# A change to a kernel

A Trainium2 kernel in raw Bass. Each change is traced through the code before it is run; then its result is given, and at the end why.

## The inputs

The reference program's inputs, by name, type and shape:

~~~text
L0_attn_a_x: float32 [2, 2048, 128]
L0_attn_a_Wq: float32 [128, 128]
L0_attn_a_bq: float32 [128]
L0_attn_a_Wk: float32 [128, 128]
L0_attn_a_bk: float32 [128]
L0_attn_a_Wv: float32 [128, 128]
L0_attn_a_bv: float32 [128]
L0_attn_a_Wo: float32 [128, 128]
L0_attn_a_bo: float32 [128]
L0_attn_b_W_up: float32 [128, 128]
L0_attn_b_W_v: float32 [128, 128]
L0_attn_b_W_proj: float32 [128, 128]
L0_attn_b_identity: float32 [128]
L0_attn_b_W_scan_raw: float32 [128, 128]
L0_ffn_Wg: float32 [128, 16]
L0_ffn_w1: float32 [16, 128, 512]
L0_ffn_w2: float32 [16, 512, 128]
~~~

## The kernel

This version passes the check below. Parts that the changes do not touch are left out, as marked.

~~~python
import concourse.bass as bass
from concourse import mybir
from contextlib import ExitStack
fp32 = mybir.dt.float32
bf16 = mybir.dt.bfloat16
i32 = mybir.dt.int32
ALU = mybir.AluOpType
ACT = mybir.ActivationFunctionType
AX = mybir.AxisListType
P = 128
B, T, D = 2, 2048, 128
N = B * T
H = 16
HD = D // H
NT = N // P
# ... lines 16 to 22 stand in the diff
    def then(self, instruction):
        self.n += 1
# ... lines 25 to 34 left out
def finish_stats(nc, steps, st, tmp, mean, var):
# ... lines 36 to 43 left out
    steps.then(nc.vector.scalar_tensor_tensor(out=var, in0=dd, scalar=0.25, in1=m2, op0=ALU.mult, op1=ALU.add))
def project(nc, c, x, Wq, bq, Wk, bk, Wv, bv, Wo, bo, Wscan, q_parts, k_parts):
    CH = 512
    NCH = N // CH
    TC = CH // P
    NB = NT // B
    with ExitStack() as cx:
        def sb(name, shape, dt=fp32):
            return cx.enter_context(nc.sbuf_tensor(name, shape, dt))
        def ps(name, shape=(P, CH)):
            return cx.enter_context(nc.psum_tensor(name, list(shape), fp32))
        sem = stage_semaphores(nc, cx, "project_")
# ... lines 56 to 75 left out
        w_loaded, b_loaded, made = sem("w_loaded"), sem("b_loaded"), sem("made")
# ... lines 77 to 88 left out
        def _(sp):
            for ch in range(NCH):
                sp.dma_start(c.X[:, ch * TC:(ch + 1) * TC, :], x_t[:, ch * TC:(ch + 1) * TC, :])\
                  .then_inc(x_loaded[ch // (NCH // B)], 16)
# ... lines 93 to 106 left out
            for k in range(4):
                sp.wait_ge(stored[k], 32 + 32 * (NCH // 4))
        @block.gpsimd
        def _(pool):
            for t, value in ((c.ident, 0.0), (c.ident_b, 0.0), (c.causal, 0.0), (c.select, 0.0),
                             (ones, 1.0)):
                nc.gpsimd.memset(t[:], value).then_inc(made, 1)
            pool.wait_ge(made, 5)
            for m in (c.ident, c.ident_b):
                nc.gpsimd.affine_select(out=m[:], in_=m[:], compare_op=ALU.not_equal, fill=1.0, base=0,
                                        pattern=[[-1, P]], channel_multiplier=1).then_inc(made, 1)
            def hide(rows, kind, half, base):
                step = 1 if kind else -1
                nc.gpsimd.affine_select(out=c.causal[rows, kind, half, :], in_=c.causal[rows, kind, half, :],
                                        compare_op=ALU.is_ge, fill=MASKED, base=step * -base, pattern=[[step, P]],
                                        channel_multiplier=-step).then_inc(made, 1)
# ... lines 123 to 125 left out
            pool.wait_ge(made, 11)
            nc.gpsimd.memset(c.causal[0:P // 2], 0.0).then_inc(made, 1)
            pool.wait_ge(made, 12)
# ... lines 129 to 131 left out
            for g in range(4):
                pool.wait_ge(made, 16 + g)
# ... lines 134 to 155 left out
        def _(dve):
            dve.sem_inc(v_done, 2)
            steps = Steps(dve, stat_steps)
# ... lines 159 to 198 left out
            nc.vector.tensor_copy(c.S[:, 1, :], psT[0][:, 0:D]).then_inc(norm_dve, 1)
            dve.wait_ge(norm_dve, 3)
        @block.scalar
        def _(act):
# ... lines 203 to 214 left out
            with act.Fori(0, NCH // 4) as it:
                for k in range(4):
# ... lines 217 to 219 left out
                    nc.scalar.activation(xnT[u][:], psT[u][:], ACT.Copy).then_inc(xT_copied, 1)
# ... lines 221 to 229 left out
        def _(pe):
# ... lines 231 to 235 left out
            pe.wait_ge(made, 7)
# ... lines 237 to 263 left out
            pe.wait_ge(xT_copied, NCH + 2)
            nc.tensor.transpose(psT[0][:, 0:D], c.S[:, 0, :], c.ident[:]).then_inc(norm_pe, 1)
def constants(nc, cx, c):
    def sb(name, shape, dt=fp32):
        return cx.enter_context(nc.sbuf_tensor(name, shape, dt))
    c.ident = sb("ident", [P, P])
    c.ident_b = sb("ident_b", [P, P], bf16)
    c.X = sb("X", [P, NT, D])
    c.S = sb("S_pair", [P, 2, D])
def attention_tensors(nc, cx, c):
    def sb(name, shape, dt=fp32):
        return cx.enter_context(nc.sbuf_tensor(name, shape, dt))
# ... lines 276 to 282 left out
def attend(nc, c, q_parts, k_parts, max_dram):
    NH = B * H
    NQ = T // P
    G = 4
# ... lines 287 to 294 left out
    GP = G // 2
    DIAGONALS = ((4,), (2, 2), (1, 1, 2), (1, 1, 1, 1))
    STEPS, MAXES = [], []
    for g in range(G):
        kts, diagonal_kts = list(range(4 * g)), list(range(4 * g, 4 * g + 4))
        tiles = [(i, ck) for ck in range(g) for i in range(4 * g, 4 * g + 4)]
        diagonal_tiles = [(i, g) for i in range(4 * g + 3, 4 * g - 1, -1)]
        for count in DIAGONALS[g]:
            for own, below, order in ((kts, diagonal_kts, STEPS), (tiles, diagonal_tiles, MAXES)):
                batch = [own.pop(0) for _ in range(4 - count)] + [below.pop(0) for _ in range(count)]
                order += [(g, kt) for kt in batch] if order is STEPS else batch
    NS = len(STEPS)
    NBATCH = NS // 4
    MIDDLE = 2
    GROUP_END = {g: sum(4 * f + 4 for f in range(g + 1)) // 4 - 1 for g in range(G)}
# ... lines 310 to 317 stand in the diff
    with ExitStack() as cx:
        def sb(name, shape, dt=fp32):
            return cx.enter_context(nc.sbuf_tensor(name, shape, dt))
        def ps(name, shape=(P, 512), dt=fp32):
            return cx.enter_context(nc.psum_tensor(name, list(shape), dt))
        sem = stage_semaphores(nc, cx, "attend_")
# ... lines 324 to 331 left out
        max_rows = [sb(f"max_rows{f}", [NQ, P], bf16) for f in range(2)]
        O_sb = [sb(f"O_sb{u}", [P, QW]) for u in range(2)]
# ... lines 334 to 344 stand in the diff
        ps_misc = ps("ps_misc")
        comb3 = ps_misc[:, 0:NQ * VW].rearrange("p (i w) -> p i w", w=VW)
        comb5 = ps_misc[:, 0:NQ * VW].rearrange("p (g o t w) -> p g o t w", g=GP, o=2, w=VW)
        newton_ps = ps_misc[:, 256:512]
# ... lines 349 to 352 left out
        ones_loaded, made, v_staged = sem("ones_loaded"), sem("made"), sem("v_staged")
        max_scored, max_reduced = sem("max_scored"), sem("max_reduced")
        neg_max_steps = sem("neg_max_steps")
        rows_in_psum = sem("rows_in_psum")
# ... lines 357 to 363 stand in the diff
            section(0, 0, 0, 0, True, True)
            with engine.Fori(0, (NH - 2) // UNROLL) as it:
                for u in range(1, UNROLL + 1):
                    section(it * UNROLL + u, it * 2 + u // R, u % R, u % 2, True, True)
            section(NH - 1, (NH - 1) // R, (NH - 1) % R, (NH - 1) % 2, True, False)
# ... lines 369 to 372 left out
        def preceding(j, r):
            return (j - 1, R - 1) if r == 0 else (j, r - 1)
# ... lines 375 to 387 stand in the diff
                rows, cols = bass.ds(s % H * HD, HD), bass.ds(s // H * T, T)
                for stack, parts, order in ((Q[r], q_parts, (0, 0, 0, 1, 1, 2)), (K[r], k_parts, (0, 1, 2, 0, 1, 0))):
                    for row, a in enumerate(order):
                        sp.dma_start(stack[p * HALF + row * HD:p * HALF + (row + 1) * HD, :], parts[a, rows, cols])\
                          .then_inc(stacks_loaded[r], 16)
            def place_max_rows(s, j, r, p, f):
                if f:
                    sp.wait_ge(misc_read, reads(s, "rows1") + 1)
                else:
                    sp.wait_ge(misc_read, reads(s - 1, "rows0") + 1)
# ... lines 398 to 402 left out
            def section(s, j, r, p):
                place_max_rows(s, j, r, p, 1)
                if not isinstance(s, int) or s < NH - 2:
                    sp.wait_ge(scored, s * NS)
# ... lines 407 to 411 left out
            sp.wait_ge(made, FILLED)
# ... lines 413 to 419 left out
            with sp.Fori(0, (NH - 2) // UNROLL - 1) as it:
                for u in range(1, UNROLL + 1):
                    section(it * UNROLL + u, it * 2 + u // R, u % R, u % 2)
            for s in range(NH - 1 - UNROLL, NH):
                section(s, s // R, s % R, s % 2)
        @block.gpsimd
        def _(pool):
            n = 0
            for t, value in [(t, 0.0) for t in Vp] + [(t, LEAST) for t in chunk_max] + [(probs0, 0.0), (ones_row, 1.0)]:
                nc.gpsimd.memset(t[:], value).then_inc(made, 1)
                n += 1
# ... lines 431 to 438 stand in the diff
            def section(s, j, r, p, exp, nxt):
                if nxt:
                    h, b = (s + 1) % H, (s + 1) // H
# ... lines 442 to 452 stand in the diff
            dve.sem_inc(max_reduced, AHEAD)
            dve.wait_ge(made, MADE)
            def negate_maxima(s, r, f):
                half = neg_max_b[r][:, f]
                nc.vector.tensor_reduce(neg_max[r][:, f, :], chunk_max[r][:, f * NQ // 2:(f + 1) * NQ // 2, :],
                                        axis=AX.X, op=ALU.max, negate=True).then_inc(neg_max_steps, 1)
# ... lines 459 to 463 left out
            def normalise(s):
                dve.wait_ge(combined, s * GP)
                nc.vector.reciprocal(inv[:], comb3[:, :, HD]).then_inc(inv_done, 1)
                dve.wait_ge(inv_done, s)
# ... lines 468 to 478 stand in the diff
                for k, (i, ck) in enumerate(MAXES if nxt else []):
                    dve.wait_ge(max_scored, (s + 1) * NS + (k + 1))
                    scores, out = ps_max[(k + r1) % R], chunk_max[r1][:, i, ck:ck + 1]
                    w = QW if ck < i // 4 else (i % 4 + 1) * P
                    nc.vector.tensor_reduce(out, scores[:, 0:w], axis=AX.X, op=ALU.max).then_inc(max_reduced, 1)
# ... lines 484 to 499 stand in the diff
        @block.scalar
        def _(act):
            act.wait_ge(made, FILLED)
            def copy_rows(s, j, r, f):
                act.wait_ge(rows_in_psum, s * 2 + (f + 1))
                wait(act, max_rows_stored[f], s * 16)
                nc.scalar.activation(max_rows[f][:], rows_ps, ACT.Copy).then_inc(misc_read, 1)
            def copy_groups(s, gp):
                batches = s * NBATCH + (GROUP_END[2 * gp + 1] + 1)
                act.wait_ge(pv_done, batches)
                wait(act, combined, s * GP + (gp - 1))
# ... lines 511 to 517 stand in the diff
                    wait(act, pv_done, s * NBATCH + (1 - NBATCH if n == 0 else n - 3 if n <= 3 else n - 2))
                    for q in range(4):
                        k = 4 * n + q
                        g, kt = STEPS[k]
                        q0 = max(0, kt - 4 * g) * P
# ... lines 523 to 537 stand in the diff
                            copy_groups(s - 1, GP - 1)
                    if n == GROUP_END[1] + 1:
                        copy_groups(s, 0)
            sections(act, section)
            copy_groups(NH - 1, GP - 1)
        @block.tensor
        def _(pe):
            pe.wait_ge(made, MADE)
# ... lines 546 to 578 left out
            def scores(s, j, r, p, k, exp, nxt):
                j1, r1 = following(j, r)
                diagonal = STEPS[k][1] >= 4 * STEPS[k][0]
                if exp:
# ... lines 583 to 588 left out
                    wait(pe, exp_done, s * NS + (k - 2))
                if nxt:
                    if k == 0:
                        pe.wait_ge(stacks_loaded[r1], j1 * 192 + 192)
                    pe.wait_ge(max_reduced, (s + 1) * NS + (AHEAD + k - 2))
# ... lines 594 to 602 left out
            def products(s, r, n):
                pe.wait_ge(exp_done, s * NS + 4 * (n + 1))
# ... lines 605 to 608 left out
                first, last_batch = (any(STEPS[4 * n + q][1] == kt for q in range(4)) for kt in (0, 4 * g + 3))
                if first and not odd:
                    wait(pe, o_copied, s * GP + g // 2)
                cols = slice(0, 32) if odd else slice(VW, VW + 32)
                for q in range(4):
                    kt = STEPS[4 * n + q][1]
                    q0 = max(0, kt - 4 * g) * P if n else 0
                    src = probs[:, n % 3 * 4 + q, q0:] if n else probs0[:, q, :]
# ... lines 617 to 639 stand in the diff
                    misc("rows1")
                    turn_rows(s, r, 1)
                    if not first:
# ... lines 643 to 674 stand in the diff
    with ExitStack() as cx:
        sem = stage_semaphores(nc, cx, "project_out_")
# ... lines 677 to 682 left out
        def _(pe):
# ... lines 684 to 704 left out
        def _(act):
            for ch in range(NCH):
# ... lines 707 to 709 left out
                nc.scalar.activation(aT[ch % 2][:], psT[ch % 2][:], ACT.Copy).then_inc(aT_copied, 1)
        @block.vector
        def _(dve):
            for ch in range(NCH):
                dve.wait_ge(y_in_psum, ch + 1)
# ... lines 715 to 725 stand in the diff
    S2 = CAP // P
    FT = F // P
    JH = J // 2
    HALF_STEPS = 15
    with ExitStack() as cx:
        def sb(n, shape, dt=fp32):
            return cx.enter_context(nc.sbuf_tensor(f"{name}_{n}", shape, dt))
        def ps(n, shape):
            return cx.enter_context(nc.psum_tensor(f"{name}_{n}", shape, fp32))
        sem = stage_semaphores(nc, cx, f"{name}_")
        X = c.X
        Wg_sb = sb("Wg", [P, E_])
# ... lines 738 to 751 left out
        earlier = [sb(f"earlier{h}", [P, E_, (h + 1) * JH]) for h in range(2)]
# ... lines 753 to 759 left out
        w1_sb = sb("w1", [P, E_, F])
        w2_sb = sb("w2", [P, E_, FT, D])
# ... lines 762 to 767 left out
        psH = [ps(f"psH{u}", [P, 1024]) for u in range(2)]
# ... lines 769 to 771 left out
        wg_loaded, made, blanked, blank_made = (sem(n) for n in ("wg_loaded", "made", "blanked", "blank_made"))
        stats, steps_done, std_done = sem("stats"), sem("steps"), sem("std_done")
        xs_in_psum, xsT_copied, logits_in_psum = (sem(n) for n in ("xs_in_psum", "xsT_copied", "logits_in_psum"))
        xs_ready, rows_copied, exp_done, counts_in_psum, counted = (
            sem(n) for n in ("xs_ready", "rows_copied", "exp_done", "counts_in_psum", "counted"))
        slots_ready, scattered = sem("slots_ready"), sem("scattered")
        w_loaded, d_loaded = sem("w_loaded"), sem("d_loaded")
# ... lines 779 to 784 stand in the diff
            sp.dma_start(Wg_sb[:], Wg).then_inc(wg_loaded, 16)
            for e in range(0, E_, 2):
                sp.dma_start(w1_sb[:, e:e + 2, :], w1[e:e + 2, :, :].rearrange("e m f -> m e f")).then_inc(w_loaded, 16)
                sp.dma_start(w2_sb[:, e:e + 2, :, :].rearrange("p e f m -> p (e f) m"),
                             w2[e:e + 2, :, :].rearrange("e (f p) m -> p (e f) m", p=P)).then_inc(w_loaded, 16)
                if e == 0:
                    sp.wait_ge(blank_made, 2)
                    sp.dma_start(dispatched[0:N, :].rearrange("(p j) w -> p j w", j=J), blank[:]).then_inc(blanked, 16)
                    sp.dma_start(routed[0:N, :].rearrange("(p j) w -> p j w", j=J), blank[:, :, 0:D])\
                      .then_inc(blanked, 16)
            sp.wait_ge(scattered, 16 * J)
            for e in range(0, E_, 2):
                if e:
                    sp.wait_ge(d_loaded, e // 2 * 16)
                sp.dma_start(d_sb[:, e * S2:(e + 2) * S2, :],
                             dispatched[e * CAP:(e + 2) * CAP, :].rearrange("(s p) w -> p s w", p=P)).then_inc(d_loaded, 16)
        @block.gpsimd
        def _(pool):
            nc.gpsimd.memset(blank[:], 0.0).then_inc(blank_made, 1)
            for t in restart:
                nc.gpsimd.memset(t[:], 1.0).then_inc(made, 1)
            nc.gpsimd.memset(up_to[:], 1.0).then_inc(made, 1)
            nc.gpsimd.memset(ones[:], 1.0).then_inc(made, 1)
            nc.gpsimd.memset(onehot[:, 0, :], 0.0).then_inc(made, 1)
            nc.gpsimd.iota(weight[:], pattern=[[0, J], [-1, E_]], base=E_, channel_multiplier=0,
# ... lines 810 to 815 stand in the diff
                           allow_small_or_imprecise_dtypes=True).then_inc(blank_made, 1)
            for t in restart:
                nc.gpsimd.memset(t[:, :, 0:1], 0.0).then_inc(made, 1)
            nc.gpsimd.affine_select(out=up_to[:], in_=up_to[:], compare_op=ALU.is_ge, fill=0.0, base=0,
                                    pattern=[[1, P]], channel_multiplier=-1).then_inc(made, 1)
            pool.wait_ge(blanked, 32)
            for half in range(2):
                pool.wait_ge(rows_copied, (half + 1) * NCH // 2)
                pool.wait_ge(slots_ready, 3 * (half + 1))
                for j in range(half * JH, (half + 1) * JH):
                    pool.indirect_dma_start(dispatched, bass.IndirectOffsetOnAxis(ap=slot_i[:, j:j + 1], axis=0),
# ... lines 827 to 836 left out
        def _(dve):
            steps = Steps(dve, steps_done)
            for j in range(J):
                nc.vector.bn_stats(st[:, j:j + 1, :], X[:, j:j + 1, :]).then_inc(stats, 1)
# ... lines 841 to 844 left out
            def normalise(half):
                for ch in range(half * NCH // 2, (half + 1) * NCH // 2):
# ... lines 847 to 849 left out
                    for i in range(TC):
                        j = ch * TC + i
                        nc.vector.tensor_scalar(xs[ch % 4][:, i, :], X[:, j, :], mean[:, j:j + 1], rstd[:, j:j + 1],
                                                ALU.subtract, ALU.mult).then_inc(xs_ready, 1)
            def route(half):
                tiles = slice(half * JH, (half + 1) * JH)
                per_token = [P, JH, E_]
                dve.wait_ge(logits_in_psum, (half + 1) * NCH // 2)
# ... lines 858 to 860 left out
                nc.vector.tensor_tensor(expd[:, tiles], logits[half], best_b, ALU.subtract).then_inc(slots_ready, 1)
# ... lines 862 to 878 left out
                steps.then(nc.vector.tensor_scalar(first_slot, rank[:, tiles], -float(CAP), float(E_ * CAP - 1), ALU.mult,
                                                   ALU.add))
                steps.then(nc.vector.tensor_tensor(slot, first_slot, loc1, ALU.add))
                steps.then(nc.vector.tensor_tensor(diff, slot, trash, ALU.subtract))
                steps.then(nc.vector.tensor_tensor(slot, diff, valid, ALU.mult))
                steps.then(nc.vector.tensor_tensor(dest, slot, trash, ALU.add))
                nc.vector.tensor_copy(slot_i[:, tiles], dest).then_inc(slots_ready, 1)
                nc.vector.tensor_copy(rows[:, tiles, D], token[:, tiles])
                dve.wait_ge(exp_done, half + 1)
                steps.then(nc.vector.tensor_reduce(total, work[:, tiles], axis=AX.X, op=ALU.add))
                nc.vector.reciprocal(rows[:, tiles, D + 1], total).then_inc(slots_ready, 1)
                assert steps.n == 5 + (half + 1) * HALF_STEPS
            dve.wait_ge(made, 10)
            normalise(0)
# ... lines 893 to 898 stand in the diff
                if e >= 2:
                    dve.wait_ge(y_sent[u], e // 2 * 32)
                nc.vector.tensor_copy(to_row[u][:], d_sb[:, e * S2:(e + 1) * S2, D]).then_inc(ids_done, 1)
                dve.wait_ge(h_in_psum, e * 2 + 2)
                nc.vector.tensor_scalar(hT[u][:, FT // 2:, :].rearrange("p f s -> p (f s)"), psH[u][:, F:], 0.0, None,
                                        ALU.max).then_inc(h_dve, 1)
                dve.wait_ge(y_in_psum, e + 1)
                for s in range(S2):
                    nc.vector.tensor_scalar(y[u][:, s, :], psY[u][:, s * D:(s + 1) * D],
                                            d_sb[:, e * S2 + s, D + 1:D + 2], None, ALU.mult).then_inc(y_done, 1)
        @block.scalar
        def _(act):
            act.wait_ge(steps_done, 4)
            nc.scalar.activation(std[:], var[:], ACT.Sqrt).then_inc(std_done, 1)
            def copy_tokens(ch):
# ... lines 914 to 916 left out
                nc.scalar.activation(xsT[ch % 2][:], psH[ch % 2][:, 0:TC * P], ACT.Copy).then_inc(xsT_copied, 1)
                nc.scalar.activation(rows[:, ch * TC:(ch + 1) * TC, 0:D], xs[ch % 4][:], ACT.Copy)\
                  .then_inc(rows_copied, 1)
            def copy_totals(half):
                tiles = slice(half * JH, (half + 1) * JH)
                act.wait_ge(counts_in_psum, 2 * (half + 1))
                nc.scalar.activation(totals[half][:].rearrange("p e j -> p j e"),
                                     psD[0][:, 0:(half + 1) * JH * E_].rearrange("p (j e) -> p j e", e=E_),
                                     ACT.Copy).then_inc(counted, 1)
                act.wait_ge(slots_ready, 3 * half + 1)
                act.wait_ge(steps_done, 5 + half * HALF_STEPS + 4)
                nc.scalar.activation(work[:, tiles], expd[:, tiles], ACT.Exp).then_inc(exp_done, 1)
            for ch in range(NCH):
                copy_tokens(ch)
# ... lines 931 to 936 stand in the diff
                    act.wait_ge(h_in_psum, e * 2 - 2)
                nc.scalar.activation(dT[e % 2][:], psD[e % 2][:, 0:CAP], ACT.Copy).then_inc(d_copied, 1)
            copy_rows(0)
            copy_rows(1)
            for e in range(E_):
# ... lines 942 to 944 left out
                nc.scalar.activation(hT[e % 2][:, 0:FT // 2, :].rearrange("p f s -> p (f s)"), psH[e % 2][:, 0:F],
# ... lines 946 to 950 left out
        def _(pe):
            pe.wait_ge(wg_loaded, 16)
            def turn_tokens(ch):
                pe.wait_ge(xs_ready, (ch + 1) * TC)
                if ch >= 2:
                    pe.wait_ge(xsT_copied, ch - 1)
# ... lines 957 to 959 left out
            def gate(ch):
                pe.wait_ge(xsT_copied, ch + 1)
                half, first = ch // (NCH // 2), ch % (NCH // 2) * TC
# ... lines 963 to 973 left out
            pe.wait_ge(made, 10)
            turn_tokens(0)
            for ch in range(NCH):
                if ch + 1 < NCH:
                    turn_tokens(ch + 1)
                gate(ch)
                if ch == NCH - 3:
# ... lines 981 to 986 stand in the diff
                    pe.wait_ge(d_copied, e - 1)
                for s in range(S2):
                    last = nc.tensor.transpose(psD[e % 2][:, s * P:(s + 1) * P], d_sb[:, e * S2 + s, 0:D], c.ident[:])
                last.then_inc(d_in_psum, 1)
            def up(e):
# ... lines 992 to 995 left out
                for f in range(FT):
                    last = nc.tensor.matmul(psH[e % 2][:, f * CAP:(f + 1) * CAP], w1_sb[:, e, f * P:(f + 1) * P],
# ... lines 998 to 1022 left out
SC = 4
CW = N // SC // P
SHIFTS = [1 << k for k in range(T.bit_length() - 1)]
RMS_EPS = 1e-8
def scan_tensors(nc, cx, c):
    def sb(name, shape, dt=fp32):
        return cx.enter_context(nc.sbuf_tensor(name, shape, dt))
# ... lines 1030 to 1039 left out
def scan_inputs(nc, c, routed, W_up, W_v, W_proj, identity):
    with ExitStack() as cx:
        def sb(name, shape, dt=fp32):
            return cx.enter_context(nc.sbuf_tensor(name, shape, dt))
        def ps(name):
            return cx.enter_context(nc.psum_tensor(name, [P, CW * P], fp32))
        sem = stage_semaphores(nc, cx, "scan_inputs_")
# ... lines 1047 to 1062 left out
        def _(sp):
            for ch in range(SC):
                sp.dma_start(c.L[ch][:], token_rows(routed, ch)).then_inc(loaded[ch], 16)
# ... lines 1066 to 1071 left out
        def _(pool):
            for ch in range(SC):
                pool.wait_ge(loaded[ch], 16)
                nc.gpsimd.tensor_tensor(c.X2[:, ch], c.X2[:, ch], c.L[ch][:], ALU.add).then_inc(summed, 1)
        @block.vector
        def _(dve):
# ... lines 1078 to 1080 left out
            tiles = c.X
            for ch in range(SC):
                dve.wait_ge(summed, ch + 1)
                for j in range(CW):
                    i = ch * CW + j
                    nc.vector.bn_stats(st[:, i:i + 1, :], tiles[:, i:i + 1, :]).then_inc(stats, 1)
# ... lines 1087 to 1108 left out
        def _(act):
# ... lines 1110 to 1123 left out
        def _(pe):
# ... lines 1125 to 1148 left out
def scan(nc, c):
    LA, LW, CE = LANES, W_LANE, CW * D
    NS = len(SHIFTS)
    G = NS * SC
# ... lines 1153 to 1156 left out
    with ExitStack() as cx:
        def sb(name, shape, dt=fp32):
            return cx.enter_context(nc.sbuf_tensor(name, shape, dt))
        def ps(name, width):
            return cx.enter_context(nc.psum_tensor(name, [P, width], fp32))
        sem = stage_semaphores(nc, cx, "scan_")
# ... lines 1163 to 1194 left out
        def wait(engine, semaphore, value):
            if not isinstance(value, int) or value > 0:
                engine.wait_ge(semaphore, value)
# ... lines 1198 to 1200 left out
        def _(sp):
            def shift_in(ch, shift):
                left, own = c.L[ch], c.q[:, ch]
                first = ch % (SC // B) == 0
# ... lines 1205 to 1233 left out
        def _(pool):
# ... lines 1235 to 1243 left out
        def _(dve):
# ... lines 1245 to 1289 left out
        def _(act):
# ... lines 1291 to 1337 left out
        def _(pe):
            def section(g, s, ch, head):
# ... lines 1340 to 1374 left out
                if reached(g, 2):
                    pe.wait_ge(weighed, g * 2 - 2)
                    wait(pe, zT_copied, (g - 2) * 2)
# ... lines 1378 to 1386 left out
                if reached(g, 2):
                    wait(pe, x_new, g - 2)
# ... lines 1389 to 1392 left out
                if head:
                    for half in range(2):
                        wait(pe, weighed, g * 2 + (half - 1))
# ... lines 1396 to 1401 left out
def scan_outputs(nc, c):
    with ExitStack() as cx:
        def ps(name):
            return cx.enter_context(nc.psum_tensor(name, [P, CW * P], fp32))
        sem = stage_semaphores(nc, cx, "scan_outputs_")
# ... lines 1407 to 1412 left out
        def _(pool):
            for ch in range(SC):
                if ch >= 2:
                    pool.wait_ge(gT_in_psum, ch - 1)
                nc.gpsimd.tensor_tensor(c.U[ch % 2][:], c.q[:, ch], c.v2[:, ch], ALU.mult).then_inc(gated, 1)
        @block.tensor
        def _(pe):
# ... lines 1420 to 1434 left out
        def _(act):
            for ch in range(SC):
# ... lines 1437 to 1439 left out
                nc.scalar.activation(c.UT[ch % 2][:], psT[ch % 2][:], ACT.Copy).then_inc(gT_copied, 1)
        @block.vector
        def _(dve):
            for ch in range(SC):
                dve.wait_ge(y_in_psum, ch + 1)
                nc.vector.tensor_tensor(c.X2[:, ch].rearrange("p j d -> p (j d)"), psY[ch % 2][:],
                                        c.X2[:, ch].rearrange("p j d -> p (j d)"), ALU.add).then_inc(y_done, 1)
            dve.wait_ge(y_done, SC)
def final_sum(nc, c, routed, out):
    with ExitStack() as cx:
        r_sb = [cx.enter_context(nc.sbuf_tensor(f"r_last{ch}", [P, CW, D], fp32)) for ch in range(SC)]
        sem = stage_semaphores(nc, cx, "final_sum_")
# ... lines 1452 to 1455 left out
        def _(sp):
            for ch in range(SC):
                sp.dma_start(r_sb[ch][:], token_rows(routed, ch)).then_inc(loaded[ch], 16)
# ... lines 1459 to 1463 left out
        def _(dve):
# ... lines 1465 to 1468 left out
def hybrid_layer(nc, x, Wq, bq, Wk, bk, Wv, bv, Wo, bo, W_up, W_v, W_proj, identity, W_scan_raw, Wg, w1, w2, out):
# ... lines 1470 to 1472 left out
    dispatched = [nc.dram_tensor(f"dispatched{k}", [2 * N, ROW], fp32).ap() for k in range(2)]
    routed = [nc.dram_tensor(f"routed{k}", [2 * N, D], fp32).ap() for k in range(2)]
    class Shared:
        pass
    c = Shared()
    with ExitStack() as cx:
        constants(nc, cx, c)
        with ExitStack() as cx_attention:
            attention_tensors(nc, cx_attention, c)
# ... lines 1482 to 1494 stand in the diff
        "L0_attn_b_W_scan_raw", "L0_ffn_Wg", "L0_ffn_w1", "L0_ffn_w2"]
def kernel(**inputs):
# ... lines 1497 to 1512 left out
~~~

## The check

Each version is built for the chip and then run in the instruction-level simulator with its race detector on. The run must end, and the outputs must be finite and agree with the reference within bounds. A version can fail by a data race, a semaphore race, a deadlock, NaN or inf, wrong values, a read of memory that it has not written, or a refusal by the build. The simulator fills memory that was never written with NaN and refuses most reads of bytes that still belong to an earlier tile.

## Change 1, to the kernel above

~~~diff
--- before.py
+++ after.py
@@ -16,7 +16,10 @@
 EPS = 1e-5
 MASKED = -1e30
 LEAST = -3e38
-NEWTON = (15 / 8, -10 / 8, 3 / 8)
+SPREAD = (3.4445, -4.7750, 2.0315)
+SETTLE = (15 / 8, -10 / 8, 3 / 8)
+POLAR = [SPREAD] * 14 + [SETTLE] * 3
+POLAR_LEAD = POLAR_LAST = 5
 class Steps:
     def __init__(self, engine, semaphore, base=0):
         self.engine, self.semaphore, self.base, self.n = engine, semaphore, base, 0
@@ -310,8 +313,11 @@
     AHEAD = 16 * NS
     FILLED, MADE = 2 * R + 2, 3 * R + 3
     FIRST_MAXES = 12
-    TURN_SECOND, COMBINE_LAST, TURN_FIRST, COMBINE_FIRST = 2, 12, 20, 24
-    NEWTON_A, NEWTON_AA, NEWTON_X = 8, 16, 32
+    TURN_SECOND, TURN_FIRST = 2, 20
+    COMBINE_LAST, COMBINE_FIRST = (11, 16), (28, 32)
+    LEAD, LEAD_STEP = [("A", 0), ("AA", 3), ("X", 6)], 8
+    LAST, LAST_STEP = [("A", 0), ("AA", 1), ("X", 3)], 4
+    assert set(POLAR[:POLAR_LEAD + POLAR_LAST]) == {SPREAD}
     assert len(set(MAXES)) == NS and all(i < NQ // 2 for i, ck in MAXES[:FIRST_MAXES])
     assert all((kt >= 4 * g) == (ck == i // 4) and (kt < 4 * g or kt - 4 * g == 3 - i % 4)
                for (g, kt), (i, ck) in zip(STEPS, MAXES))
@@ -334,11 +340,9 @@
         inv = sb("inv", [P, NQ])
         ones_row = sb("ones_row", [2, T], bf16)
         A = sb("A_newton", [P, D])
-        A_b = sb("A_b", [P, D])
         Z = sb("Z_newton", [P, D])
         Y = sb("Y_newton", [P, D])
         a_ident = sb("a_ident", [P, D])
-        b_tile = sb("b_tile", [P, D])
         ps_max = [ps(f"ps_max{u}") for u in range(R)]
         ps_s = [ps(f"ps_s{u}") for u in range(R)]
         ps_o = ps("ps_o")
@@ -357,7 +361,7 @@
         scored, exp_done, pv_done, o_copied = sem("scored"), sem("exp_done"), sem("pv_done"), sem("o_copied")
         combined, inv_done = sem("combined"), sem("inv_done")
         misc_read = sem("misc_read")
-        newton_mm, newton_pool = sem("newton_mm"), sem("newton_pool")
+        polar_mm, polar_z = sem("polar_mm"), sem("polar_z")
         block = cx.enter_context(nc.Block())
         def sections(engine, section):
             section(-1, -1, 2, 1, False, True)
@@ -375,13 +379,22 @@
         def wait(engine, semaphore, value):
             if not isinstance(value, int) or value > 0:
                 engine.wait_ge(semaphore, value)
+        LEAD_AT = {LEAD_STEP * i + at: (i, name) for i in range(POLAR_LEAD) for name, at in LEAD}
+        LEAD_EVENTS = [f"{name}{i}" for k, (i, name) in sorted(LEAD_AT.items())]
+        LEAD_EVENTS.insert(sum(k <= TURN_FIRST for k in LEAD_AT), "rows0")
+        LEAD_READS = len(LEAD_EVENTS)
+        LAST_AT = {COMBINE_LAST[1] + 2 + LAST_STEP * i + at: (i, name) for i in range(POLAR_LAST) for name, at in LAST}
+        LAST_EVENTS = [f"{name}{i}" for k, (i, name) in sorted(LAST_AT.items())]
+        assert len(LEAD_AT) == 3 * POLAR_LEAD and len(LAST_AT) == 3 * POLAR_LAST and max(LAST_AT) < NS
         def reads(s, name, nxt=True):
             if not isinstance(s, int) or s > 0:
-                order = ["rows1", "A", "comb", "Y", "rows0", "X", "end"]
+                order = ["rows1", "comb", "rows0", "end"]
                 if not nxt:
-                    order.remove("rows0")
-                return s * 6 + order.index(name)
-            return ["rows0 of head 0", "rows1", "A", "Y", "rows0", "X", "end"].index(name) if s == 0 else 0
+                    order = ["rows1", "comb"] + LAST_EVENTS + ["end"]
+                return s * 3 + LEAD_READS - 1 + order.index(name)
+            if s == 0:
+                return LEAD_READS + ["rows1", "rows0", "end"].index(name)
+            return LEAD_EVENTS.index(name)
         @block.sync
         def _(sp):
             def load(s, j, r, p):
@@ -431,8 +444,7 @@
             pool.wait_ge(made, n)
             for t in Vp:
                 nc.gpsimd.memset(t[:, :, VW + HD:VW + HD + 1], 1.0).then_inc(made, 1)
-            nc.gpsimd.memset(b_tile[:], NEWTON[1])
-            nc.gpsimd.tensor_scalar(a_ident[:], c.ident[:], NEWTON[0], None, ALU.mult).then_inc(made, 1)
+            nc.gpsimd.tensor_scalar(a_ident[:], c.ident[:], SPREAD[0], None, ALU.mult).then_inc(made, 1)
             pool.wait_ge(made, n + R + 1)
             assert (n, n + R + 1) == (FILLED, MADE)
             nc.gpsimd.tensor_tensor(c.X[:], c.X[:], c.bo_rows[:].unsqueeze(1).broadcast_to([P, NT, D]), ALU.add)
@@ -442,11 +454,6 @@
                     wait(pool, pv_done, (s - 1) * NBATCH + 1)
                     nc.gpsimd.tensor_copy(Vp[(r + 1) % R][:, :, VW:VW + HD], c.V[:, bass.ds(h, 1), bass.ds(b * 4, 4), :, :]
                                           .rearrange("p h c i d -> p (h c i) d")).then_inc(v_staged, 1)
-                if exp:
-                    pool.wait_ge(misc_read, reads(s, "A") + 1)
-                    nc.gpsimd.tensor_tensor(A_b[:], A[:], b_tile[:], ALU.mult).then_inc(newton_pool, 1)
-                    pool.wait_ge(newton_pool, s * 2 + 1)
-                    nc.gpsimd.tensor_tensor(Z[:], A_b[:], a_ident[:], ALU.add).then_inc(newton_pool, 1)
             sections(pool, section)
         @block.vector
         def _(dve):
@@ -468,11 +475,23 @@
                 nc.vector.tensor_tensor(c.A_out[:, :, bass.ds(s - 1, 1), :].rearrange("p i s d -> p i (s d)"),
                                         comb3[:, :, 0:HD], inv[:].unsqueeze(2).broadcast_to([P, NQ, HD]), ALU.mult)\
                   .then_inc(misc_read, 1)
-            def newton(s):
-                dve.wait_ge(newton_mm, s * 3 + 2)
-                dve.wait_ge(newton_pool, s * 2 + 2)
-                nc.vector.scalar_tensor_tensor(out=Y[:], in0=newton_ps[:, 0:D], scalar=NEWTON[2], in1=Z[:],
-                                               op0=ALU.mult, op1=ALU.add).then_inc(misc_read, 1)
+            def polar(s, i, name, nxt):
+                first = 0 if nxt else POLAR_LEAD
+                if name == "A":
+                    if not nxt:
+                        dve.wait_ge(polar_mm, (first + i) * 3 + 1)
+                        nc.vector.tensor_copy(A[:], newton_ps[:, 0:D]).then_inc(misc_read, 1)
+                    dve.wait_ge(misc_read, reads(s, f"A{i}", nxt) + 1)
+                    nc.vector.scalar_tensor_tensor(out=Z[:], in0=A[:], scalar=SPREAD[1], in1=a_ident[:], op0=ALU.mult,
+                                                   op1=ALU.add).then_inc(polar_z, 1)
+                if name == "AA":
+                    dve.wait_ge(polar_mm, (first + i) * 3 + 2)
+                    dve.wait_ge(polar_z, first + i + 1)
+                    nc.vector.scalar_tensor_tensor(out=Y[:], in0=newton_ps[:, 0:D], scalar=SPREAD[2], in1=Z[:],
+                                                   op0=ALU.mult, op1=ALU.add).then_inc(misc_read, 1)
+                if name == "X" and not nxt:
+                    dve.wait_ge(polar_mm, (first + i) * 3 + 3)
+                    nc.vector.tensor_copy(c.S[:].rearrange("p a d -> p (a d)"), newton_ps).then_inc(misc_read, 1)
             def section(s, j, r, p, exp, nxt):
                 first = isinstance(s, int) and s <= 0
                 r1 = (r + 1) % R
@@ -484,16 +503,17 @@
                     if k == FIRST_MAXES - 1:
                         dve.wait_ge(max_reduced, (s + 1) * NS + (AHEAD + k + 1))
                         negate_maxima(s + 1, r1, 0)
-                    if k == COMBINE_LAST + 2 and exp and not first:
+                    if k == COMBINE_LAST[1] + 1 and exp and not first:
                         normalise(s)
-                    if k == NEWTON_AA + 1 and exp:
-                        newton(s)
+                    if not exp and k - 1 in LEAD_AT:
+                        polar(s, *LEAD_AT[k - 1], True)
                 if nxt:
                     dve.wait_ge(max_reduced, (s + 1) * NS + (AHEAD + NS))
                     negate_maxima(s + 1, r1, 1)
                 else:
                     normalise(s)
-                    newton(s)
+                    for k, (i, name) in sorted(LAST_AT.items()):
+                        polar(s, i, name, False)
             sections(dve, section)
             normalise(NH)
             dve.wait_ge(misc_read, reads(NH - 1, "end", False) + 1)
@@ -511,7 +531,18 @@
                 nc.scalar.activation(O_sb[gp][:], ps_o[:], ACT.Copy).then_inc(o_copied, 1)
             def section(s, j, r, p, exp, nxt):
                 if not exp:
-                    copy_rows(0, 0, 0, 0)
+                    for k in range(NS):
+                        if k in LEAD_AT:
+                            i, name = LEAD_AT[k]
+                            if name == "A":
+                                act.wait_ge(polar_mm, i * 3 + 1)
+                                nc.scalar.activation(A[:], newton_ps[:, 0:D], ACT.Copy).then_inc(misc_read, 1)
+                            if name == "X":
+                                act.wait_ge(polar_mm, i * 3 + 3)
+                                nc.scalar.activation(c.S[:].rearrange("p a d -> p (a d)"), newton_ps, ACT.Copy)\
+                                  .then_inc(misc_read, 1)
+                        if k == TURN_FIRST:
+                            copy_rows(0, 0, 0, 0)
                     return
                 first = isinstance(s, int) and s == 0
                 for n in range(NBATCH):
@@ -523,15 +554,8 @@
                         dst = (probs0[:, q, q0:] if n == 0 else probs[:, n % 3 * 4 + q, q0:])
                         act.wait_ge(scored, s * NS + (k + 1))
                         nc.scalar.activation(dst, ps_s[(k + r) % R][:, q0:], ACT.Exp, scale=SCALE).then_inc(exp_done, 1)
-                        if k == NEWTON_A:
-                            act.wait_ge(newton_mm, s * 3 + 1)
-                            nc.scalar.activation(A[:], newton_ps[:, 0:D], ACT.Copy).then_inc(misc_read, 1)
                         if k == TURN_FIRST + 1 and nxt:
                             copy_rows(s + 1, *following(j, r), 0)
-                        if k == NEWTON_X + 1:
-                            act.wait_ge(newton_mm, s * 3 + 3)
-                            nc.scalar.activation(c.S[:].rearrange("p a d -> p (a d)"), newton_ps, ACT.Copy)\
-                              .then_inc(misc_read, 1)
                     if n == 0:
                         copy_rows(s, j, r, 1)
                         if not first:
@@ -617,23 +641,37 @@
                     last = nc.tensor.matmul(ps_o[32 * q:32 * q + 32, q0:], Vp[r][:, kt, cols], src,
                                             start=first and not odd, stop=last_batch and odd)
                 last.then_inc(pv_done, 1)
-            def combine(s, gp):
+            def combine(s, gp, tiles):
                 pe.wait_ge(o_copied, s * GP + (gp + 1))
-                for t in range(4):
+                for t in tiles:
                     last = nc.tensor.matmul(comb5[:, gp, :, t, :], O_sb[gp][:, t * P:(t + 1) * P],
                                             c.select[:].rearrange("p (o w) -> p o w", o=2), start=True, stop=True)
-                last.then_inc(combined, 1)
+                if t == 3:
+                    last.then_inc(combined, 1)
             def turn_rows(s, r, f):
                 pe.wait_ge(neg_max_steps, s * 6 + 3 * (f + 1))
                 nc.tensor.transpose(rows_ps, neg_max_b[r][:, f].rearrange("p a i -> p (a i)"), c.ident_b[:])\
                   .then_inc(rows_in_psum, 1)
+            def polar(s, i, name, nxt):
+                wait(pe, misc_read, reads(s, f"{name}{i}", nxt))
+                if name == "A":
+                    nc.tensor.matmul(newton_ps[:, 0:D], c.S[:, 0, :], c.S[:, 0, :], start=True, stop=True)\
+                      .then_inc(polar_mm, 1)
+                if name == "AA":
+                    nc.tensor.matmul(newton_ps[:, 0:D], A[:], A[:], start=True, stop=True).then_inc(polar_mm, 1)
+                if name == "X":
+                    nc.tensor.matmul(newton_ps[:, 0:D], c.S[:, 1, :], Y[:], start=True, stop=True)
+                    nc.tensor.matmul(newton_ps[:, D:], Y[:], c.S[:, 1, :], start=True, stop=True).then_inc(polar_mm, 1)
             def between(s, j, r, k, exp, nxt):
                 first = isinstance(s, int) and s == 0
                 j1, r1 = following(j, r)
                 def misc(name):
                     wait(pe, misc_read, reads(s, name, nxt))
                 if not exp:
+                    if k in LEAD_AT:
+                        polar(s, *LEAD_AT[k], True)
                     if k == TURN_FIRST:
+                        misc("rows0")
                         turn_rows(0, 0, 0)
                     return
                 if k == TURN_SECOND:
@@ -643,32 +681,29 @@
                         products(s - 1, (r - 1) % R, NBATCH - 1)
                 elif k % 4 == MIDDLE:
                     products(s, r, k // 4 - 1)
-                if k == NEWTON_A:
-                    misc("A")
-                    nc.tensor.matmul(newton_ps[:, 0:D], c.S[:, 0, :], c.S[:, 0, :], start=True, stop=True)\
-                      .then_inc(newton_mm, 1)
-                if k == COMBINE_LAST and not first:
+                if k in COMBINE_LAST and not first:
                     misc("comb")
-                    combine(s - 1, GP - 1)
-                if k == NEWTON_AA:
-                    misc("Y")
-                    nc.tensor.matmul(newton_ps[:, 0:D], A[:], A[:], start=True, stop=True).then_inc(newton_mm, 1)
+                    combine(s - 1, GP - 1, range(0, 2) if k == COMBINE_LAST[0] else range(2, 4))
                 if k == TURN_FIRST and nxt:
                     misc("rows0")
                     turn_rows(s + 1, r1, 0)
-                if k == COMBINE_FIRST:
-                    misc("X")
-                    combine(s, 0)
-                if k == NEWTON_X:
-                    nc.tensor.matmul(newton_ps[:, 0:D], c.S[:, 1, :], Y[:], start=True, stop=True)
-                    nc.tensor.matmul(newton_ps[:, D:], Y[:], c.S[:, 1, :], start=True, stop=True).then_inc(newton_mm, 1)
+                if k in COMBINE_FIRST:
+                    if nxt:
+                        misc("end")
+                    else:
+                        wait(pe, misc_read, reads(s, LAST_AT[min(x for x in LAST_AT if x >= k)][1]
+                                                  + str(LAST_AT[min(x for x in LAST_AT if x >= k)][0]), nxt))
+                    combine(s, 0, range(0, 2) if k == COMBINE_FIRST[0] else range(2, 4))
+                if not nxt and k in LAST_AT:
+                    polar(s, *LAST_AT[k], nxt)
             def section(s, j, r, p, exp, nxt):
                 for k in range(NS):
                     scores(s, j, r, p, k, exp, nxt)
                     between(s, j, r, k, exp, nxt)
             sections(pe, section)
             products(NH - 1, (NH - 1) % R, NBATCH - 1)
-            combine(NH - 1, GP - 1)
+            pe.wait_ge(misc_read, reads(NH - 1, "end", False))
+            combine(NH - 1, GP - 1, range(4))
 def project_out(nc, c):
     TC = 4
     NCH = NT // TC
@@ -715,11 +750,54 @@
                 x = c.X[:, ch * TC:(ch + 1) * TC, :].rearrange("p i d -> p (i d)")
                 nc.vector.tensor_tensor(x, psY[ch % 2][:], x, ALU.add).then_inc(y_done, 1)
             dve.wait_ge(y_done, NCH)
+class Polar:
+    def __init__(self, nc, c, sb, sem, steps, banks):
+        self.nc, self.c, self.steps = nc, c, steps
+        self.A, self.Y, self.Z = (sb(n, [P, D]) for n in ("A_polar", "Y_polar", "Z_polar"))
+        self.scaled_ident = {step: sb(f"ident_{n}", [P, D]) for step, n in ((SPREAD, "spread"), (SETTLE, "settle"))}
+        self.ps_A, self.ps_AA, self.ps_X, self.ps_XT = (bank[:, 0:D] for bank in banks)
+        (self.made, self.A_in_psum, self.A_read, self.AA_in_psum, self.Y_done, self.X_in_psum, self.S_copied,
+         self.ST_copied) = (sem(n) for n in ("polar_made", "A_in_psum", "A_read", "AA_in_psum", "Y_done", "X_in_psum",
+                                             "S_copied", "ST_copied"))
+    def on_gpsimd(self, pool):
+        for step, t in self.scaled_ident.items():
+            self.nc.gpsimd.tensor_scalar(t[:], self.c.ident[:], step[0], None, ALU.mult).then_inc(self.made, 1)
+    def on_vector(self, dve, i):
+        vector, (_, b, a2) = self.nc.vector, self.steps[i]
+        dve.wait_ge(self.made, 2)
+        dve.wait_ge(self.A_in_psum, i + 1)
+        vector.tensor_copy(self.A[:], self.ps_A).then_inc(self.A_read, 1)
+        vector.scalar_tensor_tensor(out=self.Z[:], in0=self.ps_A, scalar=b, in1=self.scaled_ident[self.steps[i]][:],
+                                    op0=ALU.mult, op1=ALU.add).then_inc(self.A_read, 1)
+        dve.wait_ge(self.AA_in_psum, i + 1)
+        dve.wait_ge(self.A_read, 2 * i + 2)
+        vector.scalar_tensor_tensor(out=self.Y[:], in0=self.ps_AA, scalar=a2, in1=self.Z[:], op0=ALU.mult, op1=ALU.add)\
+              .then_inc(self.Y_done, 1)
+        dve.wait_ge(self.X_in_psum, 2 * i + 1)
+        vector.tensor_copy(self.c.S[:, 0, :], self.ps_X).then_inc(self.S_copied, 1)
+    def on_scalar(self, act, i):
+        act.wait_ge(self.X_in_psum, 2 * i + 2)
+        self.nc.scalar.activation(self.c.S[:, 1, :], self.ps_XT, ACT.Copy).then_inc(self.ST_copied, 1)
+    def on_tensor(self, pe, i):
+        tensor, S, S_T = self.nc.tensor, self.c.S[:, 0, :], self.c.S[:, 1, :]
+        if i:
+            pe.wait_ge(self.S_copied, i)
+        tensor.matmul(self.ps_A, S, S, start=True, stop=True).then_inc(self.A_in_psum, 1)
+        pe.wait_ge(self.A_read, 2 * i + 1)
+        tensor.matmul(self.ps_AA, self.A[:], self.A[:], start=True, stop=True).then_inc(self.AA_in_psum, 1)
+        pe.wait_ge(self.Y_done, i + 1)
+        if i:
+            pe.wait_ge(self.ST_copied, i)
+        tensor.matmul(self.ps_X, S_T, self.Y[:], start=True, stop=True).then_inc(self.X_in_psum, 1)
+        tensor.matmul(self.ps_XT, self.Y[:], S_T, start=True, stop=True).then_inc(self.X_in_psum, 1)
+    def tensor_done(self, pe):
+        pe.wait_ge(self.S_copied, len(self.steps))
+        pe.wait_ge(self.ST_copied, len(self.steps))
 E_ = 16
 F = 512
 CAP = (N + E_ - 1) // E_
 ROW = D + 2
-def moe(nc, c, name, Wg, w1, w2, dispatched, routed):
+def moe(nc, c, name, Wg, w1, w2, dispatched, routed, polar_steps):
     J = NT
     TC = 4
     NCH = J // TC
@@ -779,6 +857,7 @@
         d_in_psum, d_copied, h_in_psum, h_act, h_dve, y_in_psum, y_done, ids_done = (
             sem(n) for n in ("d_in_psum", "d_copied", "h_in_psum", "h_act", "h_dve", "y_in_psum", "y_done", "ids_done"))
         y_sent = [sem(f"y_sent{u}") for u in range(2)]
+        polar = Polar(nc, c, sb, sem, polar_steps, [psH[0][:, 0:512], psH[0][:, 512:], psH[1][:, 0:512], psH[1][:, 512:]])
         block = cx.enter_context(nc.Block())
         @block.sync
         def _(sp):
@@ -810,6 +889,8 @@
                            allow_small_or_imprecise_dtypes=True).then_inc(made, 1)
             nc.gpsimd.iota(token[:], pattern=[[P, J]], base=0, channel_multiplier=1,
                            allow_small_or_imprecise_dtypes=True).then_inc(made, 1)
+            if polar_steps:
+                polar.on_gpsimd(pool)
             pool.wait_ge(blank_made, 1)
             pool.wait_ge(made, 7)
             nc.gpsimd.iota(blank[:, :, D:D + 1], pattern=[[1, J]], base=N, channel_multiplier=J,
@@ -893,6 +974,8 @@
             normalise(1)
             route(0)
             route(1)
+            for i in range(len(polar_steps)):
+                polar.on_vector(dve, i)
             for e in range(E_):
                 u = e % 2
                 dve.wait_ge(d_loaded, (e // 2 + 1) * 16)
@@ -931,6 +1014,8 @@
                 if ch == NCH - 2:
                     copy_totals(0)
             copy_totals(1)
+            for i in range(len(polar_steps)):
+                polar.on_scalar(act, i)
             def copy_rows(e):
                 act.wait_ge(d_in_psum, e + 1)
                 if e >= 2:
@@ -981,6 +1066,11 @@
                     count(0)
             count(1)
             pe.wait_ge(steps_done, 5 + HALF_STEPS + 7)
+            if polar_steps:
+                pe.wait_ge(xsT_copied, NCH)
+                for i in range(len(polar_steps)):
+                    polar.on_tensor(pe, i)
+                polar.tensor_done(pe)
             def turn(e):
                 pe.wait_ge(d_loaded, (e // 2 + 1) * 16)
                 if e >= 2:
@@ -1482,13 +1572,13 @@
             project(nc, c, x, Wq, bq, Wk, bk, Wv, bv, Wo, bo, W_scan_raw, q_parts, k_parts)
             attend(nc, c, q_parts, k_parts, max_dram)
             project_out(nc, c)
-        moe(nc, c, "m0", Wg, w1, w2, dispatched[0], routed[0])
+        moe(nc, c, "m0", Wg, w1, w2, dispatched[0], routed[0], POLAR[POLAR_LEAD + POLAR_LAST:])
         with ExitStack() as cx_scan:
             scan_tensors(nc, cx_scan, c)
             scan_inputs(nc, c, routed[0][0:N, :], W_up, W_v, W_proj, identity)
             scan(nc, c)
             scan_outputs(nc, c)
-        moe(nc, c, "m1", Wg, w1, w2, dispatched[1], routed[1])
+        moe(nc, c, "m1", Wg, w1, w2, dispatched[1], routed[1], [])
         final_sum(nc, c, routed[1][0:N, :], out)
 _INS = ["L0_attn_a_x", "L0_attn_a_Wq", "L0_attn_a_bq", "L0_attn_a_Wk", "L0_attn_a_bk", "L0_attn_a_Wv", "L0_attn_a_bv",
         "L0_attn_a_Wo", "L0_attn_a_bo", "L0_attn_b_W_up", "L0_attn_b_W_v", "L0_attn_b_W_proj", "L0_attn_b_identity",
~~~

### Trace

**Step 1. The hunks in order.**
- Constants: `POLAR` is 14 `SPREAD` then 3 `SETTLE`; lead 5, last 5.
- Schedule: `COMBINE_LAST` is (11, 16), `COMBINE_FIRST` is (28, 32); `LEAD` and `LAST` tables appear.
- Buffers: `A_b` and `b_tile` go.
- Semaphores: `newton_mm`/`newton_pool` become `polar_mm`/`polar_z`.
- `reads` is renumbered for `misc_read`.
- Pool: `a_ident` is scaled by `SPREAD[0]`; the per-head Newton work goes.
- DVE, ACT and PE in `attend`: polar steps in section -1 and in section NH-1 only; `combine` is split in halves.
- New class `Polar`: five SBUF tiles, four PSUM slices, eight semaphores.
- `moe`: takes `polar_steps`, puts `Polar` on `psH`; m0 gets 7 steps, m1 none.

**Step 2. Lead numbering.** NS = 4+8+12+16 = 40. `LEAD_AT` keys are 0,3,6, 8,11,14, 16,19,22, 24,27,30, 32,35,38. Keys up to 20 number 8, so `rows0` has index 8, after AA2, and `LEAD_READS` is 16. Increments in section -1: ACT for each A and X, DVE for each Y, ACT for `rows0`: 5+5+5+1 = 16. The count agrees.

**Step 3. Lead data flow.** i=0: PE at k=0 writes `newton_ps` with SᵀS, `polar_mm`=1. ACT waits 1, copies A, `misc_read`=1. PE at k=3 waits 1, writes AA, `polar_mm`=2. DVE at its k=1 waits `misc_read` 1, writes Z; at k=4 waits `polar_mm` 2 and `polar_z` 1, writes Y, `misc_read`=2. PE at k=6 waits 2, writes both products, `polar_mm`=3; ACT copies into `c.S`, `misc_read`=3, which A1 at k=8 awaits. Can A be overwritten while DVE still reads it for Z? A1's copy follows X0, which follows Y0, which waited on `polar_z`. That order is complete. X4 at k=38 gives `polar_mm` 15 and `misc_read` 16.

**Step 4. Does the lead lock?** PE `scores` waits for `AHEAD + k - 2` maxima. DVE reduces number k before its polar part, and that part needs only PE work at k-1. At k=20 PE waits 8, which needs Y2, made by DVE at its k=20 after `max_scored` 21; `scores(20)` precedes `between(20)`. ACT handles A2 at 16, rows at 20, X2 at 22, the order in which PE issues them. `turn_rows` needs `negate_maxima` from DVE k=11. No cycle forms.

**Step 5. Middle numbering.** Section 0 gives `rows1` 16, `rows0` 17, `end` 18. Section 1: 3+15+0 = 18, comb 19, rows0 20, end 21. Section 2 starts at 21. SP uses `reads(s - 1, "rows0") + 1` with a register s; for s=1 the formula gives 0+15+2+1 = 18, the same as the head-0 list. The only head-0 value where formula and list differ is `rows1`, and SP's register form never asks for that at head 0.

**Step 6. Split combine.** `if t == 3` increments only in the second half, so `combined` still rises by 2 per head. In section s, PE at k=11 waits `o_copied` 2s; ACT's `copy_groups(s - 1, GP - 1)` sits in its first batches, and its `pv_done` comes from products at k=2. DVE normalises at k=17, after PE's half at 16. PE at k=20 waits for that read. At 28 and 32 `misc("end")` means rows0 has been read, hence also comb. Could O_sb[0] be overwritten between the halves? `copy_groups(s+1, 0)` waits `combined` 2s+1, which only the second half supplies. Closed.

**Step 7. Last section, s=31.** `rows1` = 93+15 = 108, equal to section 30's end. comb 109, the fifteen LAST events 110 to 124, end 125. `LAST_AT` runs 18,19,21, 22,23,25, 26,27,29, 30,31,33, 34,35,37. PE at 18 waits 110, so the comb read is over. DVE's loop over MAXES is empty, so it goes to `normalise(31)` and then the fifteen events in PE's order. `polar_mm` runs from 16 to 30, `polar_z` from 6 to 10.

Combine at k=28 waits for the index of X2, so AA2 (issued at 27) has been read; at 32 it waits for X3's, with AA3 issued at 31. No reader holds the `ps_misc` bank then. The tail waits 125 before the final combine, and `normalise(NH)` makes 126, the number DVE awaits.

**Step 8. Pool removals.** The `b_tile` memset carried no increment, so MADE = 3R+3 holds. The waits on `newton_pool` went with its increments. DVE waits MADE before it reads `a_ident`.

**Step 9. Polar in moe: banks.** `psH[u]` is 4 KiB per partition, two banks, so A, AA, X and XT have four banks. Does PE writing AA collide with DVE's Z read of `ps_A`? PE waits `A_read` 2i+1 and Z may still run, but AA is in `psH[0][:, 512:]`, another bank. X and XT likewise differ. The Trainium skill's PSUM page raises a collision only on one bank and quadrant. Before the first A, `pe.wait_ge(xsT_copied, NCH)` shows that ACT has read all token transposes; `tensor_done` closes before `up` writes `psH`. The lines that place `logits` are left out; DVE reads them before its step 27, which PE awaits.

**Step 10. Polar in moe: loops.** i=0: A_in_psum 1; copy and Z make A_read 2; AA; Y waits A_read 2; X_in_psum 1 and 2; DVE copies S, ACT copies Sᵀ. i=1: PE waits S_copied 1, then ST_copied 1 before rewriting X and XT. Y is rewritten only after AA_in_psum 2, which PE issues after XT of i=0, and matmuls complete in order. `c.S[:, 1, :]` is written at X_in_psum 2i+2, after both readers. i=6 ends with 7 and 7. Before this, DVE ends `route(1)` needing only ACT's `exp_done`; ACT's `copy_totals(1)` precedes `on_scalar`; PE waits on DVE step 27. There is no circle.

**Step 11. Operands, names, space.** Each `scalar_tensor_tensor` has one PSUM input. `polar_made` gets its 2 from Pool, which reads only `c.ident`. `Y_done` and `y_done` differ. In m1 nothing reads the unwritten tiles. Growth is 2.5 KiB per partition in moe; the total cannot be formed.

**Step 12. Values.** A SPREAD step multiplies a small singular value by about 3.44, fourteen times about 3e7. Values then lie near 0.7 to 1.2. SETTLE takes 0.7 to 0.947 and 1.2 to 1.023, then cubes the error twice. X = (Sᵀ stored)ᵀY and YᵀSᵀ remain transposes up to rounding. The result in `c.S` is complete before the scan.

**Step 13. Forecast.** No fault was found. The riskiest access is the half combine at k=28 and 32 amid the last section's polar writes in `ps_misc`; the wait on the next LAST event closes it. Left-out placements and the unseen tolerance leave some doubt. A pass is expected.

Verdict before the run: it passes the check (chance of passing: 88 in 100).

### Result

The version passed the check. It also gave the right result on a Trainium2 chip.

## Why change 1 passed

A near version failed with a data race:

~~~text
PsumBankConflict: PSUM bank conflict (core 0): PE WRITE(ps_misc) and the earlier DVE READ(ps_misc) both use PSUM bank 7, partitions 0-31, and nothing orders them: the earlier instruction is DVE instruction #1665 and engine PE is only synchronized with DVE instructions through #1664.
Prior Instruction I-3092 : DVE TensorCopy wait:S[attend_polar_mm]>=30 out=[dt.float32@S_pair_set:[[256, 128], [1, 256]]] in=[dt.float32@ps_misc_set+256:[[512, 128], [1, 256]]]  update:S[attend_misc_read]++1
[cut]
~~~

From that version to this one:

~~~diff
--- before.py
+++ after.py
@@ -703,4 +703,5 @@
             sections(pe, section)
             products(NH - 1, (NH - 1) % R, NBATCH - 1)
+            pe.wait_ge(misc_read, reads(NH - 1, "end", False))
             combine(NH - 1, GP - 1, range(4))
 def project_out(nc, c):
~~~

The easiest place to break was the tail after the last head. In section NH-1, DVE copies `newton_ps` into `c.S` for the last X step, and PE then runs `combine(NH - 1, GP - 1, range(4))` into other columns of the same `ps_misc`. Disjoint columns do not help: the PSUM skill page counts a conflict by bank and quadrant.

The line that orders them is `pe.wait_ge(misc_read, reads(NH - 1, "end", False))`. The value is 93 + 15 + 17 = 125, and the 125th increment is that very copy.

The near version differs by this line alone. Its message names the DVE TensorCopy that waits `attend_polar_mm` >= 30, the fifteenth product of the last head, with `ps_misc` as input. PE was synchronized only through DVE #1664 and the read is #1665. The message gives no line for the PE write, but it is the tail `combine`: the added wait stands right before that call, and the polar products in `ps_misc` all come before the thirtieth `polar_mm` increment that the DVE read awaits. Without the wait, `combine` waits only on `o_copied`, which ACT increments.

In the kernel before the change, the last X copy was ACT's (`if k == NEWTON_X + 1:`), ahead of `copy_groups(NH - 1, GP - 1)` on the same queue, so `o_copied` covered it. Moving the copy to DVE removed that cover.

The trace in hindsight. The forecast was right. Step 7 decided it: "The tail waits 125 before the final combine" recounts correctly. Step 13 ranked the half combine at 28 and 32 as riskiest; the near run broke at the tail instead.

False steps. Step 4: "that part needs only PE work at k-1"; the DVE step that writes Z waits on `misc_read` for ACT's copy of `A`, so it needs ACT as well, though ACT in turn follows PE. Step 10: "needing only ACT's `exp_done`"; `route` also has `dve.wait_ge(logits_in_psum, (half + 1) * NCH // 2)`, a wait on PE. Step 11: "Each `scalar_tensor_tensor` has one PSUM input"; in `attend`, the one writing Z reads `A` and `a_ident`, both SBUF, so it has none.

Step 9 rested partly on left-out lines, for where `logits` lies; the place of `copy_groups(s - 1, GP - 1)` in step 6 is printed, under `if n == 0:`. The pass settles the tolerance and space doubts for this run.

To carry over. When a read of a shared PSUM bank moves to another engine, check each later write to that bank, the tail after the loop included, for a wait on the new reader's semaphore; the old reader's queue order no longer covers it.
